# Feed-forward weight scaling: per-block dequantisation of the gate and up weights moved from GpSimd to ScalarE, with new counts on its semaphore

A Trainium2 kernel in raw Bass, reviewed for correctness before it was run.

## The reference

~~~python
import numpy as np
import jax
import jax.numpy as jnp
def _softmax(x, axis=-1):
    return jax.nn.softmax(x, axis=axis)
def _gelu(x):
    return jax.nn.gelu(x, approximate=True)
def _silu(x):
    return jax.nn.silu(x)
def _sigmoid(x):
    return jax.nn.sigmoid(x)
def _layernorm(x, axis=-1, eps=1e-05):
    m = jnp.mean(x, axis=axis, keepdims=True)
    v = jnp.var(x, axis=axis, keepdims=True)
    return (x - m) / jnp.sqrt(v + eps)
def _scatter_add(tgt, idx, src, axis=0):
    return tgt.at[idx].add(src)
def _segment_sum(src, seg, n):
    return jax.ops.segment_sum(src, seg, n)
kernel_name = 'mk_decoder_postln_d1_seqx_r4_838ca9'
def setup_inputs(seed: int=0):
    np.random.seed(seed)
    _w = jnp.asarray
    def _rec_inputs():
        import jax
        import jax.numpy as jnp
        _rk = jax.random.key(seed)
        x = -0.0005207 + 1.001 * jax.random.normal(jax.random.fold_in(_rk, 1), (2, 512, 1024), jnp.float32)
        _lenS = 512 - jax.random.randint(jax.random.fold_in(_rk, 7), (2,), 0, max(1, 512 // 4) + 1, jnp.int32)
        _lenS2 = 1024 - jax.random.randint(jax.random.fold_in(_rk, 8), (2,), 0, max(1, 1024 // 4) + 1, jnp.int32)
        _ctx_4096P = jax.random.normal(jax.random.fold_in(_rk, 11), (2, 16, 1024), jnp.float32)
        _ctx_4096c = jax.random.dirichlet(jax.random.fold_in(_rk, 511), 0.3 * jnp.ones((16,), jnp.float32), (2, 1024))
        _ctx_4096t = jnp.einsum('bsk,bkd->bsd', _ctx_4096c, _ctx_4096P)
        _ctx_4096t = _ctx_4096t * jax.lax.rsqrt(jnp.mean(jnp.square(_ctx_4096t)) + 1e-12) * 0.953939
        ctx_4096 = -0.00010331 + 0.999899 * (_ctx_4096t + 0.3 * jax.random.normal(jax.random.fold_in(_rk, 611), (2, 1024, 1024), jnp.float32))
        return (x, ctx_4096)
    x, ctx_4096 = _rec_inputs()
    def _L0_attn_setup():
        import jax, jax.numpy as jnp
        import numpy as np
        from jax import lax
        H = 1024
        DIN = 2048
        N = 16
        K = 4
        R = 64
        B_SZ = 2
        L = 512
        EPS = 1e-06
        def rmsnorm(x, w):
            return x * lax.rsqrt(jnp.mean(x * x, axis=-1, keepdims=True) + EPS) * w
        def _selective_scan(x, dt, A, Bm, Cm):
            xT = jnp.transpose(x, (2, 0, 1))
            dtT = jnp.transpose(dt, (2, 0, 1))
            BT = jnp.transpose(Bm, (2, 0, 1))
            CT = jnp.transpose(Cm, (2, 0, 1))
            def step(h, inp):
                x_t, dt_t, B_t, C_t = inp
                dA = jnp.exp(dt_t[..., None] * A)
                dBx = dt_t[..., None] * B_t[:, None, :] * x_t[..., None]
                h = dA * h + dBx
                y = jnp.einsum('bdn,bn->bd', h, C_t)
                return (h, y)
            h0 = jnp.zeros((x.shape[0], x.shape[1], A.shape[1]), dtype=x.dtype)
            _, ys = lax.scan(step, h0, (xT, dtT, BT, CT))
            return jnp.transpose(ys, (1, 2, 0))
        key = jax.random.key(seed)
        ks = jax.random.split(key, 8)
        hidden_states = jax.random.normal(ks[0], (B_SZ, L, H), dtype=jnp.float32)
        s = 0.02
        in_proj_w = jax.random.normal(ks[1], (H, 2 * DIN), dtype=jnp.float32) * s
        conv_w = jax.random.normal(ks[2], (DIN, K), dtype=jnp.float32) * 0.2
        conv_b = jax.random.normal(ks[3], (DIN,), dtype=jnp.float32) * 0.02
        x_proj_w = jax.random.normal(ks[4], (R + 2 * N, DIN), dtype=jnp.float32) * s
        dt_proj_w = jax.random.normal(ks[5], (DIN, R), dtype=jnp.float32) * s
        dt_bias = jax.random.normal(ks[6], (DIN,), dtype=jnp.float32) * 0.5 - 4.0
        A_log = jnp.log(jnp.broadcast_to(jnp.arange(1, N + 1, dtype=jnp.float32)[None, :], (DIN, N)))
        D_param = jnp.ones((DIN,), dtype=jnp.float32)
        out_proj_w = jax.random.normal(ks[7], (H, DIN), dtype=jnp.float32) * s
        dt_ln_w = jnp.ones((R,), dtype=jnp.float32)
        B_ln_w = jnp.ones((N,), dtype=jnp.float32)
        C_ln_w = jnp.ones((N,), dtype=jnp.float32)
        return dict(hidden_states=hidden_states, in_proj_w=in_proj_w, conv_w=conv_w, conv_b=conv_b, x_proj_w=x_proj_w, dt_proj_w=dt_proj_w, dt_bias=dt_bias, A_log=A_log, D_param=D_param, out_proj_w=out_proj_w, dt_ln_w=dt_ln_w, B_ln_w=B_ln_w, C_ln_w=C_ln_w)
    _L0_attn_all = _L0_attn_setup()
    _L0_attn_in = {k: v for k, v in _L0_attn_all.items() if k in ('in_proj_w', 'conv_w', 'conv_b', 'x_proj_w', 'dt_proj_w', 'dt_bias', 'A_log', 'D_param', 'out_proj_w', 'dt_ln_w', 'B_ln_w', 'C_ln_w')}
    del _L0_attn_all
    def _L0_xattn_setup():
        import jax, jax.numpy as jnp
        import numpy as np
        B, Q, D = (8, 64, 1024)
        CTX = 1024
        H, KV, HD = (16, 4, 96)
        G = H // KV
        key = jax.random.key(seed)
        ks = jax.random.split(key, 6)
        s = 0.02
        return {'latents': jax.random.normal(ks[0], (B, Q, D), jnp.float32), 'context': jax.random.normal(ks[1], (B, CTX, D), jnp.float32), 'Wq': jax.random.normal(ks[2], (H * HD, D), jnp.float32) * s, 'Wk': jax.random.normal(ks[3], (KV * HD, D), jnp.float32) * s, 'Wv': jax.random.normal(ks[4], (KV * HD, D), jnp.float32) * s, 'Wo': jax.random.normal(ks[5], (D, H * HD), jnp.float32) * s}
    _L0_xattn_all = _L0_xattn_setup()
    _L0_xattn_in = {k: v for k, v in _L0_xattn_all.items() if k in ('Wq', 'Wk', 'Wv', 'Wo')}
    del _L0_xattn_all
    def _L0_ffn_setup():
        import jax, jax.numpy as jnp
        import numpy as np
        BS = 128
        FP8_MAX = 448.0
        def act_quant(x):
            T, K = x.shape
            xb = x.reshape(T, K // BS, BS)
            amax = jnp.max(jnp.abs(xb), axis=-1)
            scale = amax / FP8_MAX + 1e-12
            xq = (xb / scale[:, :, None]).reshape(T, K)
            return (xq, scale)
        def linear_dsv3(x, wq, w_scale):
            T, K = x.shape
            N = wq.shape[0]
            xq, xs = act_quant(x)
            xdq = (xq.reshape(T, K // BS, BS) * xs[:, :, None]).reshape(T, K)
            wdq = (wq.reshape(N // BS, BS, K // BS, BS) * w_scale[:, None, :, None]).reshape(N, K)
            return xdq @ wdq.T
        key = jax.random.key(seed)
        ks = jax.random.split(key, 4)
        DIM, INTER = (1024, 3584)
        def make_qweight(k, n, m):
            w = jax.random.normal(k, (n, m), dtype=jnp.float32) * 0.02
            wb = w.reshape(n // BS, BS, m // BS, BS)
            amax = jnp.max(jnp.abs(wb), axis=(1, 3))
            scale = amax / FP8_MAX + 1e-12
            wq = (wb / scale[:, None, :, None]).reshape(n, m)
            return (wq, scale)
        x = jax.random.normal(ks[0], (2, 256, DIM), dtype=jnp.float32)
        w1, w1_scale = make_qweight(ks[1], INTER, DIM)
        w3, w3_scale = make_qweight(ks[2], INTER, DIM)
        w2, w2_scale = make_qweight(ks[3], DIM, INTER)
        return {'x': x, 'w1': w1, 'w1_scale': w1_scale, 'w3': w3, 'w3_scale': w3_scale, 'w2': w2, 'w2_scale': w2_scale}
    _L0_ffn_all = _L0_ffn_setup()
    _L0_ffn_in = {k: v for k, v in _L0_ffn_all.items() if k in ('w1', 'w1_scale', 'w3', 'w3_scale', 'w2', 'w2_scale')}
    del _L0_ffn_all
    return {'x': x, 'ctx_4096': ctx_4096, 'L0_attn_in_proj_w': _L0_attn_in['in_proj_w'], 'L0_attn_conv_w': _L0_attn_in['conv_w'], 'L0_attn_conv_b': _L0_attn_in['conv_b'], 'L0_attn_x_proj_w': _L0_attn_in['x_proj_w'], 'L0_attn_dt_proj_w': _L0_attn_in['dt_proj_w'], 'L0_attn_dt_bias': _L0_attn_in['dt_bias'], 'L0_attn_A_log': _L0_attn_in['A_log'], 'L0_attn_D_param': _L0_attn_in['D_param'], 'L0_attn_out_proj_w': _L0_attn_in['out_proj_w'], 'L0_attn_dt_ln_w': _L0_attn_in['dt_ln_w'], 'L0_attn_B_ln_w': _L0_attn_in['B_ln_w'], 'L0_attn_C_ln_w': _L0_attn_in['C_ln_w'], 'L0_xattn_Wq': _L0_xattn_in['Wq'], 'L0_xattn_Wk': _L0_xattn_in['Wk'], 'L0_xattn_Wv': _L0_xattn_in['Wv'], 'L0_xattn_Wo': _L0_xattn_in['Wo'], 'L0_ffn_w1': _L0_ffn_in['w1'], 'L0_ffn_w1_scale': _L0_ffn_in['w1_scale'], 'L0_ffn_w3': _L0_ffn_in['w3'], 'L0_ffn_w3_scale': _L0_ffn_in['w3_scale'], 'L0_ffn_w2': _L0_ffn_in['w2'], 'L0_ffn_w2_scale': _L0_ffn_in['w2_scale']}
def reference(x, ctx_4096, L0_attn_in_proj_w, L0_attn_conv_w, L0_attn_conv_b, L0_attn_x_proj_w, L0_attn_dt_proj_w, L0_attn_dt_bias, L0_attn_A_log, L0_attn_D_param, L0_attn_out_proj_w, L0_attn_dt_ln_w, L0_attn_B_ln_w, L0_attn_C_ln_w, L0_xattn_Wq, L0_xattn_Wk, L0_xattn_Wv, L0_xattn_Wo, L0_ffn_w1, L0_ffn_w1_scale, L0_ffn_w3, L0_ffn_w3_scale, L0_ffn_w2, L0_ffn_w2_scale):
    import jax
    import jax.numpy as jnp
    def _L0_attn_ref(hidden_states, in_proj_w, conv_w, conv_b, x_proj_w, dt_proj_w, dt_bias, A_log, D_param, out_proj_w, dt_ln_w, B_ln_w, C_ln_w):
        import jax, jax.numpy as jnp
        import numpy as np
        from jax import lax
        H = 1024
        DIN = 2048
        N = 16
        K = 4
        R = 64
        B_SZ = 2
        L = 512
        EPS = 1e-06
        def rmsnorm(x, w):
            return x * lax.rsqrt(jnp.mean(x * x, axis=-1, keepdims=True) + EPS) * w
        def _selective_scan(x, dt, A, Bm, Cm):
            xT = jnp.transpose(x, (2, 0, 1))
            dtT = jnp.transpose(dt, (2, 0, 1))
            BT = jnp.transpose(Bm, (2, 0, 1))
            CT = jnp.transpose(Cm, (2, 0, 1))
            def step(h, inp):
                x_t, dt_t, B_t, C_t = inp
                dA = jnp.exp(dt_t[..., None] * A)
                dBx = dt_t[..., None] * B_t[:, None, :] * x_t[..., None]
                h = dA * h + dBx
                y = jnp.einsum('bdn,bn->bd', h, C_t)
                return (h, y)
            h0 = jnp.zeros((x.shape[0], x.shape[1], A.shape[1]), dtype=x.dtype)
            _, ys = lax.scan(step, h0, (xT, dtT, BT, CT))
            return jnp.transpose(ys, (1, 2, 0))
        proj = hidden_states @ in_proj_w
        x, z = jnp.split(proj, 2, axis=-1)
        x = jnp.transpose(x, (0, 2, 1))
        z = jnp.transpose(z, (0, 2, 1))
        Lq = x.shape[-1]
        xp = jnp.pad(x, ((0, 0), (0, 0), (K - 1, 0)))
        xc = conv_b[None, :, None]
        for k in range(K):
            xc = xc + conv_w[None, :, k:k + 1] * xp[:, :, k:k + Lq]
        xc = jax.nn.silu(xc)
        ssm_p = jnp.einsum('bdl,ed->ble', xc, x_proj_w)
        dt_r = rmsnorm(ssm_p[..., :R], dt_ln_w)
        Bm = rmsnorm(ssm_p[..., R:R + N], B_ln_w)
        Cm = rmsnorm(ssm_p[..., R + N:], C_ln_w)
        dt = jnp.einsum('blr,dr->bdl', dt_r, dt_proj_w)
        dt = jax.nn.softplus(dt + dt_bias[None, :, None])
        A = -jnp.exp(A_log)
        Bm = jnp.transpose(Bm, (0, 2, 1))
        Cm = jnp.transpose(Cm, (0, 2, 1))
        ys = _selective_scan(xc, dt, A, Bm, Cm)
        y = (ys + D_param[None, :, None] * xc) * jax.nn.silu(z)
        return jnp.einsum('bdl,hd->blh', y, out_proj_w)
    def _L0_xattn_ref(latents, context, Wq, Wk, Wv, Wo):
        import jax, jax.numpy as jnp
        import numpy as np
        B, Q, D = (8, 64, 1024)
        CTX = 1024
        H, KV, HD = (16, 4, 96)
        G = H // KV
        b, q_len, _ = latents.shape
        hidden = jnp.concatenate([context, latents], axis=1)
        s_len = hidden.shape[1]
        q = (latents @ Wq.T).reshape(b, q_len, H, HD)
        k = (hidden @ Wk.T).reshape(b, s_len, KV, HD)
        v = (hidden @ Wv.T).reshape(b, s_len, KV, HD)
        q = q.transpose(0, 2, 1, 3).reshape(b, KV, G, q_len, HD)
        k = k.transpose(0, 2, 1, 3)
        v = v.transpose(0, 2, 1, 3)
        scale = 1.0 / jnp.sqrt(jnp.asarray(HD, q.dtype))
        scores = jnp.einsum('bkgqd,bksd->bkgqs', q, k) * scale
        attn = jax.nn.softmax(scores.astype(jnp.float32), axis=-1).astype(q.dtype)
        out = jnp.einsum('bkgqs,bksd->bkgqd', attn, v)
        out = out.reshape(b, H, q_len, HD).transpose(0, 2, 1, 3).reshape(b, q_len, H * HD)
        return out @ Wo.T
    def _L0_ffn_ref(x, w1, w1_scale, w3, w3_scale, w2, w2_scale):
        import jax, jax.numpy as jnp
        import numpy as np
        BS = 128
        FP8_MAX = 448.0
        def act_quant(x):
            T, K = x.shape
            xb = x.reshape(T, K // BS, BS)
            amax = jnp.max(jnp.abs(xb), axis=-1)
            scale = amax / FP8_MAX + 1e-12
            xq = (xb / scale[:, :, None]).reshape(T, K)
            return (xq, scale)
        def linear_dsv3(x, wq, w_scale):
            T, K = x.shape
            N = wq.shape[0]
            xq, xs = act_quant(x)
            xdq = (xq.reshape(T, K // BS, BS) * xs[:, :, None]).reshape(T, K)
            wdq = (wq.reshape(N // BS, BS, K // BS, BS) * w_scale[:, None, :, None]).reshape(N, K)
            return xdq @ wdq.T
        B, S, D = x.shape
        xf = x.reshape(-1, D)
        g = linear_dsv3(xf, w1, w1_scale)
        u = linear_dsv3(xf, w3, w3_scale)
        h = jax.nn.silu(g) * u
        y = linear_dsv3(h, w2, w2_scale)
        return y.reshape(B, S, D)
    x = _layernorm(x + _L0_attn_ref(x, L0_attn_in_proj_w, L0_attn_conv_w, L0_attn_conv_b, L0_attn_x_proj_w, L0_attn_dt_proj_w, L0_attn_dt_bias, L0_attn_A_log, L0_attn_D_param, L0_attn_out_proj_w, L0_attn_dt_ln_w, L0_attn_B_ln_w, L0_attn_C_ln_w), axis=-1)
    x = _layernorm(x + _L0_xattn_ref(x, ctx_4096, L0_xattn_Wq, L0_xattn_Wk, L0_xattn_Wv, L0_xattn_Wo), axis=-1)
    x = _layernorm(x + _L0_ffn_ref(x, L0_ffn_w1, L0_ffn_w1_scale, L0_ffn_w3, L0_ffn_w3_scale, L0_ffn_w2, L0_ffn_w2_scale), axis=-1)
    return x
_drawn_inputs = setup_inputs
def setup_inputs(seed=0):
    import zlib
    import numpy as np
    out = dict(_drawn_inputs(seed))
    spreads = {'L0_attn_D_param': (1.0, 0.6),
     'L0_attn_dt_ln_w': (1.0, 0.6),
     'L0_attn_B_ln_w': (1.0, 0.6),
     'L0_attn_C_ln_w': (1.0, 0.6)}
    factors = {'L0_attn_conv_b': 8.0,
     'L0_attn_x_proj_w': 4.076,
     'L0_attn_dt_proj_w': 8.0,
     'L0_attn_dt_bias': 8.0,
     'L0_attn_A_log': 7.41,
     'L0_ffn_w1_scale': 2.839}
    for name, (base, spread) in spreads.items():
        noise = np.random.default_rng([zlib.crc32(name.encode()), seed]).standard_normal(out[name].shape)
        drawn = base * np.exp(spread * noise) if base else spread * noise
        out[name] = jnp.asarray(drawn.astype(out[name].dtype))
    for name, factor in factors.items():
        out[name] = (out[name] * factor).astype(out[name].dtype)
    return out
~~~

## The kernel before

This version passed the check below.

Parts that the change does not touch are left out, as marked.

~~~python
from collections import namedtuple
from collections import namedtuple
from contextlib import ExitStack
import numpy as np
import concourse.bass as bass
from concourse import mybir
F32 = mybir.dt.float32
F32R = mybir.dt.float32r
ALU = mybir.AluOpType
ACT = mybir.ActivationFunctionType
AX_X = mybir.AxisListType.X
P = 128
B, L, H = 2, 512, 1024
TOK = B * L
HT = H // P
DIN, NS, R, KC = 2048, 16, 64, 4
IT = DIN // P
E = R + 2 * NS
ZN = IT - 2
CTX = 1024
NH, KV, HD = 16, 4, 96
G = NH // KV
S = CTX + L
ST = S // P
QT = L // P
FF = 3584
FT = FF // P
RMS_EPS, LN_EPS = 1e-6, 1e-5
BASE = 16640
TOP = 229344
LINE = 512
class Phase:
    def __init__(self, nc):
        self.nc, self.banks, self.sems = nc, ExitStack(), []
    def bank(self, name, shape):
        return self.banks.enter_context(self.nc.psum_tensor(name, shape, F32))
    def sem(self, name):
        self.sems.append(self.nc.alloc_semaphore(name))
        return self.sems[-1]
    def release(self):
# ... lines 41 to 47 left out
        for s in self.sems:
            self.nc.release_semaphore(s)
# ... lines 50 to 73 left out
class OutputSteps:
    AHEAD, ROUNDED = 2, 1
# ... lines 76 to 107 left out
    def product(self, pool, n):
        s = n % 2
        pool.wait_ge(self.silu_done, n + 1)
        self.nc.gpsimd.tensor_tensor(self.a[s][:], self.a[s][:], self.gate[s][:], ALU.mult).then_inc(self.gated, 1)
    def round(self, act, n):
        s = n % 2
# ... lines 114 to 125 left out
class FirstLoads:
    FROM, KT, KH = 112 * 1024, NH * HD // P, NH * HD // P // 2
    HEAD = B * NH - 6
# ... lines 129 to 141 left out
def mamba_in(nc, res, d, ps_all, scan):
# ... lines 143 to 145 left out
    NT = 2 * IT - ZN
    ND = 4
# ... lines 148 to 199 left out
    XP_LAST = IT + 1
# ... lines 201 to 251 left out
    def scalar(act):
# ... lines 253 to 288 left out
        def exponentials(i):
# ... lines 290 to 293 left out
            act.wait_ge(abs_done, i + 1)
            nc.scalar.activation(ee[i % ND][:], ee[i % ND][:], ACT.Exp, scale=-1.0).then_inc(e_done, 1)
        def logarithm(i):
            act.wait_ge(e_done, i + 1)
# ... lines 298 to 314 left out
    def vector(dve):
# ... lines 316 to 331 left out
        with dve.Fori(0, IT // 2) as j:
            for s in range(2):
# ... lines 334 to 341 left out
                nc.vector.tensor_scalar(acc[s][:], xz[s][:, :, 0:L], cw[:, m, 0:1], cb[:, bass.ds(m, 1)],
                                        ALU.mult, ALU.add).then_inc(conv_step, 1)
                for t in range(1, KC):
                    a, o = (acc, pre) if t % 2 else (pre, acc)
                    dve.wait_ge(conv_step, 4 * m + t)
                    nc.vector.scalar_tensor_tensor(o[s][:], xz[s][:, :, t:t + L], cw[:, m, t:t + 1], a[s][:],
                                                   ALU.mult, ALU.add).then_inc(conv_step, 1)
                dve.wait_ge(xc_hi_done, m + 1)
                nc.vector.tensor_tensor(xc_lo[s][:], xc4[:, :, m, :], f32(xc_hi[s][:]),
# ... lines 351 to 357 left out
        dve.wait_ge(rr_done, 1)
        nc.vector.scalar_tensor_tensor(dtr[0:R], ssm[0:R], lnw[0:R, 0:1], sq[0:R], ALU.mult, ALU.mult).then_inc(n_done, 1)
        nc.vector.scalar_tensor_tensor(bcn, bcn, lnw[R:E, 0:1], sq[R:E], ALU.mult, ALU.mult).then_inc(bc_done, 1)
        dve.wait_ge(left, NT + 1)
        for i in range(IT):
# ... lines 363 to 376 left out
    def gpsimd(pool):
# ... lines 378 to 384 left out
        for i in range(IT):
# ... lines 386 to 390 left out
            if i >= 2:
                pool.wait_ge(u_st[i % 2], 16 * (i // 2))
            nc.gpsimd.tensor_tensor(uu[i % 2][:], dd[i % ND][:], xc4[:, :, i, :], ALU.mult).then_inc(u_done, 1)
    def tensor(pe):
        def main(m, s, between=None, at=0):
# ... lines 396 to 442 left out
def mamba_scan(nc, res, d, ps_all, steps):
    def sem(n):
        return res.sem("scan_" + n)
    NIT = B * IT
    CG = 4
    CW = P // CG
    NB = NS // CG
    NK = NS // 2
    NP = NK * NIT
    SL, SG, SA = 4, 4, 3
    NSUM = NP // 2
    KW = KV * HD
    KF = KW // P
    TOKS = 256
    NCH = B * CTX // TOKS
    CV = TOKS // P
    NZ = B * ZN
    PLAN = [[("k", 0, 8), ("v", 0, 8), ("k", 1, 8), ("v", 1, 8), ("k", 2, 8)]]
# ... lines 461 to 474 left out
    KV_END = max(ENDS["k", KF * NCH - 1], ENDS["v", CV * NCH - 1])
    GI = KV_END // NB + 1
    GN = 4
    GATE_FIRST, GATE_EVERY = 2 * ENDS["z", ZN - 1] + 14, 12
    ZC = 2
# ... lines 480 to 532 left out
    BY_POOL = (0, NK // 2)
    FEWER = range(GI + 2, GI + 5)
    BEHIND = SL - 1
    EARLY = 3
# ... lines 537 to 569 left out
    def product(pool, n):
# ... lines 571 to 578 left out
        nc.gpsimd.tensor_tensor(dbx[n % SL][:].rearrange("p (h l) -> p h l", h=2), u[it % 2][:, c:c + 2],
                                b_bc[b][:, k // 2].unsqueeze(1).to_broadcast([P, 2, L]),
                                ALU.mult).then_inc(dbx_ready, 1)
    def sync(sp, before, free_early):
        def store(it):
# ... lines 584 to 635 left out
    def scalar(act, before):
        def diagonal(it):
            nc.scalar.activation(d_diag[it % 2][:], ident[:], ACT.Copy, scale=d_p[:, it % IT:it % IT + 1]).then_inc(diag_done, 1)
        def store_keys(q):
            c, i = divmod(q, KF)
# ... lines 641 to 677 left out
        def silu(g):
            act.wait_ge(zs_ld, 16 * (g + 1))
            nc.scalar.activation(zs[:], zs[:], ACT.Silu).then_inc(zs_done, 1)
        def after(it):
            act.wait_ge(summed, CG * NB * (it + 1))
            act.wait_ge(y_st[it % 2], 16 * (it // 2))
# ... lines 684 to 692 left out
        act.wait_ge(a_exp_done, 1)
        nc.scalar.activation(a_neg[:], a_exp[:], ACT.Copy, scale=-1.0).then_inc(a_done, 1)
        act.wait_ge(a_done, 1)
        diagonal(0)
        for n in range(NP):
# ... lines 698 to 719 left out
            for h in range(2):
                c = 2 * (k % 2) + h
                e = 2 * k + h
                nc.scalar.activation(at[:, h * L + h:(h + 1) * L], dt[it % 2][:, c, h:L], ACT.Exp,
                                     scale=a_neg[:, it % IT, e:e + 1]).then_inc(a_ready, 1)
            nc.scalar.activation(at[:, L:L + 1], ident[:, 0:1], ACT.Copy, scale=0.0).then_inc(a_ready, 1)
        for n in range(steps.AHEAD):
            steps.silu(act, n)
# ... lines 728 to 733 left out
    def vector(dve):
        def times_c(n):
# ... lines 736 to 738 left out
            nc.vector.tensor_tensor(g[n % SG][:].rearrange("p (h l) -> p h l", h=2),
                                    ps_a[n % SA].rearrange("p (h l) -> p h l", h=2),
                                    c_bc[n // (NP // B)][:, n % NK // 2].unsqueeze(1).to_broadcast([P, 2, L]),
                                    ALU.mult).then_inc(g_ready, 1)
        for n in range(NP):
            dve.wait_ge(dbx_ready, n + 1)
# ... lines 745 to 747 left out
            out = g[n % SG] if by_pool(n) else ps_a[n % SA]
            nc.vector.tensor_tensor_scan(out[:], ps_a[n % SA], dbx[n % SL][:], 0.0, ALU.mult, ALU.add).then_inc(scanned, 1)
            if n and not by_pool(n - 1):
                if n % (NP // B) == 2:
# ... lines 752 to 756 left out
    def gpsimd(pool):
        def times_c(n):
# ... lines 759 to 762 left out
            nc.gpsimd.tensor_tensor(v, v, c_bc[b][:, n % NK // 2].unsqueeze(1).to_broadcast([P, 2, L]),
                                    ALU.mult).then_inc(g_pool, 1)
        def gate(i):
            pool.wait_ge(ya_ld[i // GN], 16)
            pool.wait_ge(zs_done, i // GN + 1)
            nc.gpsimd.tensor_tensor(ya[:, i], ya[:, i], zs[:, i % GN], ALU.mult).then_inc(ya_done, 1)
        for n in range(NP):
            if n >= EARLY:
# ... lines 771 to 873 left out
class Norm:
# ... lines 875 to 899 left out
    def add(self, dve, m):
        dve.wait_ge(self.set, 2)
        dve.wait_ge(self.total_done, m)
        self.nc.vector.tensor_tensor(self.total[:], self.total[:], self.tile(m), ALU.add).then_inc(self.total_done, 1)
# ... lines 904 to 916 left out
    def center_tile(self, dve, m):
        dve.wait_ge(self.mean_done, 1)
        self.nc.vector.tensor_tensor(self.tile(m), self.tile(m), self.ps_mean, ALU.subtract).then_inc(self.c_done, 1)
# ... lines 920 to 941 left out
    def squares(self, act, tiles):
        for m in tiles:
# ... lines 944 to 946 left out
            self.nc.scalar.activation(self.sq[m % 2][:], self.tile(m), ACT.Square).then_inc(self.sq_done, 1)
# ... lines 948 to 956 left out
    def scale_tile(self, dve, m):
        self.nc.vector.tensor_tensor(self.tile(m), self.tile(m), self.rstd[:], ALU.mult).then_inc(self.out_done, 1)
    def scale(self, dve):
        self.invert(dve)
        for m in range(self.by_vector):
            self.scale_tile(dve, m)
    def pool(self, pool):
        pool.wait_ge(self.rstd_done, 1)
        pool.wait_ge(self.c_done, HT)
        for m in range(self.by_vector, HT):
            self.nc.gpsimd.tensor_tensor(self.tile(m), self.tile(m), self.rstd[:], ALU.mult).then_inc(self.out_pool, 1)
# ... lines 968 to 983 left out
def project_norm_qkv(nc, res, d, ps, heads, steps):
# ... lines 985 to 987 left out
    KT = IT
    NSTEP = KT
    KW = KV * HD
    KF = KW // P
    QF = NH * HD // P
    VT = L // P
# ... lines 994 to 1084 left out
    def scalar(act):
# ... lines 1086 to 1099 left out
        def values(b, i):
# ... lines 1101 to 1103 left out
            if n >= 2:
                act.wait_ge(v_st[n % 2], 16 * (n // 2))
            nc.scalar.activation(vb[n % 2][:], ps_v[:, n % 2, 0:KW], ACT.Copy, scale=rstd_col[b][:, i:i + 1]).then_inc(vb_done, 1)
            act.wait_ge(vb_done, n + 1)
            act.dma_start(d["v"][b, :, :, CTX // P + i].rearrange("g p d -> p g d"),
# ... lines 1109 to 1142 left out
    def vector(dve):
# ... lines 1144 to 1174 left out
        def keys(b):
            dve.wait_ge(rstd_done, b + 1)
            for i in range(KF):
                dve.wait_ge(k_mm, KF * b + i + 1)
                if b:
                    dve.wait_ge(k_st, 16 * KF * b)
                nc.vector.tensor_tensor(kb[i][:], rstd[b][:], ps_k[:, i], ALU.mult).then_inc(kb_done, 1)
        def split_wq(m):
            dve.wait_ge(wq_hi_done, m + 1)
            nc.vector.tensor_tensor(wq_lo[m % 2][:], wq[m % 2][:], f32(wq_hi[m % 2][:]), ALU.subtract).then_inc(wq_lo_done, 1)
        def query(m):
            if m >= 2:
                dve.wait_ge(q_st[m % 2], 16 * (m // 2))
            for b in range(B):
                dve.wait_ge(q_mm, B * m + b + 1)
                nc.vector.tensor_tensor(qb[m % 2][:, b], rstd[b][:], ps_q[:, m % 2, b], ALU.mult).then_inc(qb_done, 1)
        nc.vector.memset(mean_w[:], 1.0 / H).then_inc(const_set, 1)
        nc.vector.memset(eps[:, 0:1], LN_EPS).then_inc(const_set, 1)
# ... lines 1193 to 1226 left out
    def gpsimd(pool):
        def add_squares(b):
            for m in range(1, HT):
# ... lines 1230 to 1232 left out
                nc.gpsimd.tensor_tensor(sq_total[b][:], sq_total[b][:], sq[m % 2][:], ALU.add).then_inc(sq_used[b], 1)
        def scale(b):
            pool.wait_ge(rstd_done, b + 1)
            pool.wait_ge(h_lo_done[b], HT)
            pool.wait_ge(sq_done[b], HT)
            for m in range(HT):
                nc.gpsimd.tensor_tensor(one(b, m), one(b, m), rstd[b][:], ALU.mult).then_inc(x1_done, 1)
        for n in range(steps.AHEAD, NSTEP):
            steps.product(pool, n)
# ... lines 1242 to 1332 left out
def attention(nc, res, d, ps, attn, ahead):
    def sem(n):
        return res.sem("at_" + n)
    NHD = B * NH
    NW = B * KV
    SCALE = 1.0 / float(HD) ** 0.5
    NSL = 6
    NQ = 4
    LAG = 4
# ... lines 1342 to 1363 left out
    NB = S // L
# ... lines 1365 to 1377 left out
    SET, POOL_SET = 10, 5
    Q_SET = 4
    SPLIT_AT = ((1, 4), (1, 7), (1, 10), (2, 1), (2, 4), (2, 9))
    MAX_AT = (0, 2, 5, 7)
# ... lines 1382 to 1455 left out
    def scalar(act):
        for hd in range(NHD):
            w, g = divmod(hd, G)
            for t in range(ST):
                n = ST * hd + t
                act.wait_ge(s_mm, n + 1)
                if n >= NSL:
                    act.wait_ge(p_lo_done, n - NSL + 1)
                nc.scalar.activation(p[t % NSL][:], ps_s[t % 2], ACT.Exp, scale=SCALE).then_inc(exp_done, 1)
                act.wait_ge(exp_done, n + 1)
                if n >= NSL:
# ... lines 1467 to 1516 left out
    def divide(dve, hd):
# ... lines 1518 to 1520 left out
        for c in range(0, HD, NB1):
            nc.vector.tensor_tensor(on[hd % 2][c:c + NB1], ps_o[hd % 2][c:c + NB1], rs[HD:P], ALU.mult).then_inc(on_done, 1)
    def last_reciprocals(dve):
        reciprocals(dve, NHD - 1)
# ... lines 1525 to 1625 left out
def heads_and_feed_forward(nc, res, d, steps, carried, attn, out, ahead):
# ... lines 1627 to 1630 left out
    with nc.Block() as block:
        @block.sync
        def _(sp):
            nonlocal forward
            first.sync(sp)
            heads.sync(sp, lambda: (early.release(), carried.release()))
            forward = attention_out_feed_forward(nc, res, d, ps, heads, attn, out, ahead)
            forward.sync(sp)
        @block.scalar
        def _(act):
            first.scalar(act)
            heads.scalar(act)
            forward.scalar(act)
        @block.vector
        def _(dve):
            first.vector(dve)
            heads.vector(dve)
            forward.vector(dve)
        @block.gpsimd
        def _(pool):
            first.gpsimd(pool)
            heads.gpsimd(pool)
            forward.gpsimd(pool)
        @block.tensor
        def _(pe):
            first.tensor(pe)
            heads.tensor(pe, lambda t: first.banks_free(pe, t))
            forward.tensor(pe)
def attention_out_feed_forward(nc, res, d, ps, heads, attn, out, ahead):
    KT = NH * HD // P
    KH = KT // 2
    NLB = 2 * HT
    HK = HT // 2
    NJ = FT // 2
    NM = 7
    NW, NX = 8, 4
# ... lines 1667 to 1670 left out
    a_hi, a_lo = zip(*((attn_at(f"a_hi{b}", [P, KT, L], F32R), attn_at(f"a_lo{b}", [P, KT, L], F32R)) for b in range(B)))
    x_hi, x_lo, x_at = [None] * NM, [None] * NM, [0] * NM
    for q in (0, 5, 1, 2, 3, 4, 6):
        x_at[q] = sb.at
# ... lines 1675 to 1701 left out
    w_hi, w_lo = [], []
    for s in range(NW):
        if s == NW - 1:
            wo_at = Arena(nc, "ff_wo", sb.at)
        w_hi.append(sb(f"w_hi{s}", [P, HK, P], F32R))
# ... lines 1707 to 1712 left out
    down_at = Arena(nc, "ff_down", sb.at)
    raw = [sb(f"raw{s}", [P, 2, HT, P]) for s in range(2)]
    ar, hr = ([down_at(f"{n}{s}", [P, L]) for s in range(NX)] for n in ("ar", "hr"))
    assert down_at.at <= sb.at
    scales = [sb(f"scale{n}", [P, FT * HT]) for n in range(3)]
    mean_w2, eps2 = sb("mean_w2", [P, P]), sb("eps2", [P, 2])
    ps_o = [ps[:, s] for s in range(2)]
# ... lines 1720 to 1726 left out
    RING = (2, 3, 0, 1, 4, 5)
    banks = [RING[n] for n in (0, 1, 2, 3, 4, 5, 0, 2, 0, 2, 1, 0, 3, 1)]
    first = len(order)
    order += [(h, q) for h in range(2, 2 * NJ) for q in range(NM)]
    NP = len(order)
    banks += [RING[n % 6] for n in range(first, NP)]
    at = {hq: n for n, hq in enumerate(order)}
    sums = [sum(q in (1, 2, 3, 4) for _, q in order[:n + 1]) for n in range(NP)]
    ND = NM * NJ
    pieces = [(q, k) for q in (0, 5, 1, 2, 3, 4, 6) for k in range(HK)]
    piece = {qk: n for n, qk in enumerate(pieces)}
    sets = ((0, 1, 2, 6), (3, 4, 5, 7))
    def raw_wo(n):
        return wo[n % 2] if n else ahead.wo
    def x_block(q, k):
        half, b = {0: (0, 0), 1: (0, 0), 2: (0, 0), 3: (1, 1), 4: (0, 1), 5: (1, 0), 6: (1, 0)}[q]
        return y[:, HK * half + k, b * L:(b + 1) * L]
    def bank(h, q):
        return ps[:, banks[at[h, q]]]
    def kept_p0(h):
        return u3 if h == 1 else p0
    def left(h, q):
        e, c = {0: (0, 0), 5: (0, 1), 6: (1, 1)}.get(q, (None, None))
        return bank_s(h) if e is None else raw[h % 2][:, e, HK * c:HK * (c + 1)]
    a_ld = [sem(f"a_ld{i}") for i in range(KT // 2)]
    wo_ld = [sem(f"wo_ld{s}") for s in range(2)]
    v_ld = [sem(f"v_ld{i}") for i in range(HK)]
    a_hi_done, a_lo_done = sem("a_hi_done"), sem("a_lo_done")
    wo_hi_done, wo_lo_done, wo_used = sem("wo_hi_done"), sem("wo_lo_done"), sem("wo_used")
    v_done, sc_ld = sem("v_done"), sem("sc_ld")
    x_hi_done, x_lo_done, xt_done = sem("x_hi_done"), sem("x_lo_done"), sem("xt_done")
    x_st = [sem(f"x_st{i}") for i in range(3)]
    raw_ld = [sem(f"raw_ld{s}") for s in range(2)]
    ws_done, s_done, w_hi_done, w_lo_done, mm = sem("ws_done"), sem("s_done"), sem("w_hi_done"), sem("w_lo_done"), sem("mm")
    p0_done, u2_done, u3_done, u4_done = sem("p0_done"), sem("u2_done"), sem("u3_done"), sem("u4_done")
    c11_done, c12_done, c21_done, c22_done = sem("c11_done"), sem("c12_done"), sem("c21_done"), sem("c22_done")
    sg11_done, sg12_done, sg21_done, sg22_done = sem("sg11_done"), sem("sg12_done"), sem("sg21_done"), sem("sg22_done")
    h11_done, h12_done, h21_done, h22_done = sem("h11_done"), sem("h12_done"), sem("h21_done"), sem("h22_done")
    t_done, h_st, t_st = sem("t_done"), sem("h_st"), sem("t_st")
    w2_ld, w2s_done, v_sum, ac_st = sem("w2_ld"), sem("w2s_done"), sem("v_sum"), sem("ac_st")
# ... lines 1767 to 1781 left out
    def sync(sp):
# ... lines 1783 to 1791 left out
        def load_raw(h):
            if h >= 2:
                sp.wait_ge(w_lo_done, at[h - 2, 6] + 1)
            for e in range(2):
                sp.dma_start(raw[h % 2][:, e], d[("w_1", "w_3")[h % 2]][2 * (h // 2) + e]).then_inc(raw_ld[h % 2], 16)
        def store_x(i, m, b):
            sp.dma_start(d["x2"][m, :, b * L:(b + 1) * L].rearrange("m p t -> p m t"),
                         y[:, m, b * L:(b + 1) * L]).then_inc(x_st[i], 16)
        def load_w2(j):
            if j:
                sp.wait_ge(ac_st, 16 * NM * j)
            else:
                sp.wait_ge(x_lo_done, len(pieces))
# ... lines 1805 to 1855 left out
        for n, name in enumerate(("s_1", "s_3", "s_2")):
            sp.dma_start(scales[n][:], d[name].partition_broadcast(P)).then_inc(sc_ld, 16)
        for n in range(NLB, NLB + 2):
            load_wo(n)
# ... lines 1860 to 1870 left out
        for j in range(NJ):
# ... lines 1872 to 1882 left out
            if j:
                store_w2(j)
        sp.wait_ge(ac_st, 16 * NM * NJ)
        sp.wait_ge(h_st, 48 * (NJ - 1))
        sp.wait_ge(w_lo_done, NP)
# ... lines 1888 to 1906 left out
    def scalar(act):
# ... lines 1908 to 1912 left out
                act.wait_ge(ahead.wo_ld, 32)
            nc.scalar.activation(wo_hi[n % 2][:], raw_wo(n)[:], ACT.Copy).then_inc(wo_hi_done, 1)
        def split_a(b, pair):
            c = slice(2 * pair, 2 * pair + 2)
            if b:
                act.wait_ge(a_ld[pair], 16)
            else:
                act.wait_ge(ahead.a_ld, 16)
            nc.scalar.activation(a_hi[b][:, c], a_raw[b][:, c], ACT.Copy).then_inc(a_hi_done, 1)
        def round_x(q, wait, ks=range(HK)):
            for k in ks:
                wait(q, k)
                nc.scalar.activation(x_hi[q][:, k], x_block(q, k), ACT.Copy).then_inc(x_hi_done, 1)
        def x_ready(q, k):
            half, b = {0: (0, 0), 5: (1, 0), 3: (1, 1)}[q]
            ln_x[b].wait_tile(act, HK * half + k)
        def t_ready(q, k):
            act.wait_ge(xt_done, HK * (1, 2, 4, 6).index(q) + k + 1)
        def round_w(n):
            h, q = order[n]
            if n >= NW:
                act.wait_ge(mm, n - NW + 1)
            elif n == NW - 1:
                act.wait_ge(wo_used, B * NLB)
            else:
                act.wait_ge(a_lo_done, KT)
            if q in (1, 2, 3, 4):
                act.wait_ge(s_done, sums[n])
            else:
                act.wait_ge(ws_done, h + 1)
            nc.scalar.activation(w_hi[n % NW][:], left(h, q), ACT.Copy).then_inc(w_hi_done, 1)
        def keep_p0(h):
            act.wait_ge(mm, at[h, 0] + 1)
            if h >= 2:
                act.wait_ge(c11_done, h)
                act.wait_ge(u2_done, h)
            nc.scalar.activation(kept_p0(h)[:], bank(h, 0), ACT.Copy).then_inc(p0_done, 1)
        def silu(h, q, i, ready, done):
            j = h // 2
            act.wait_ge(ready, h + 1)
            if j:
                act.wait_ge(h_st, 48 * j)
                act.wait_ge(t_done, 4 * j)
            else:
                act.wait_ge(x_lo_done, len(pieces))
                for s in x_st:
                    act.wait_ge(s, 16)
            nc.scalar.activation(hb[i][:], bank(h, q), ACT.Silu).then_inc(done, 1)
        def round_down(n):
            act.wait_ge(ar_ld[n % NX], 16 * (n // NX + 1))
            act.wait_ge(mm, NP + n - NW + 1)
            nc.scalar.activation(w_hi[(NP + n) % NW][:].rearrange("p k m -> p (k m)"), ar[n % NX][:],
                                 ACT.Copy).then_inc(w_hi_done, 1)
            act.wait_ge(hr_ld[n % NX], 16 * (n // NX + 1))
# ... lines 1967 to 1988 left out
        split_a(0, 2)
        split_wo(1)
        heads.values_done(act)
        for i in range(3, KT // 2):
            split_a(0, i)
        for n in range(2, NLB + 2):
            split_wo(n)
            if n in (9, 13, 17):
                i = (9, 13, 17).index(n)
                split_a(1, 2 * i)
                split_a(1, 2 * i + 1)
        ln_x[0].table(act)
        for n in range(2, NLB):
            if n == 14:
                round_x(0, x_ready, range(2))
            if n == 15:
                round_x(5, x_ready, range(2))
            split_wo(NLB + n)
            if 3 <= n < 3 + HT:
                ln_x[0].squares(act, [n - 3])
            if 6 <= n < 6 + NW - 1:
                round_w(n - 6)
            if n == 3 + HT + 1:
                ln_x[0].root(act)
            if n == 14:
                round_x(0, x_ready, range(2, HK))
            if n == 15:
                round_x(5, x_ready, range(2, HK))
        ln_x[1].squares(act, range(HT))
        round_w(7)
        keep_p0(0)
        ln_x[1].root(act)
        keep_p0(1)
        round_x(1, t_ready)
        round_w(8)
        round_x(2, t_ready)
        round_w(9)
        round_x(3, x_ready)
        round_w(10)
        round_x(4, t_ready)
        round_w(11)
        round_x(6, t_ready)
        round_w(12)
        round_w(13)
        for n, (h, q) in enumerate(order):
            if h >= 2 and q == 0:
                keep_p0(h)
            if first <= n + NW < NP:
                round_w(n + NW)
            if n >= NP - NX:
                round_down(n + NX - NP)
            if h % 2 == 0:
                if q == 3:
                    silu(h, 3, 1, c12_done, sg12_done)
                elif q == 4:
                    silu(h, 1, 3, c22_done, sg22_done)
                elif q == 5:
                    silu(h, 5, 0, c11_done, sg11_done)
                elif q == 6:
                    silu(h, 6, 2, c21_done, sg21_done)
        act.wait_ge(const2, 2)
        nc.scalar.activation(eps2[:, 1:2], eps2[:, 0:1], ACT.Sqrt).then_inc(const2, 1)
        for n in range(ND):
            if n + NX < ND:
                round_down(n + NX)
            if n == NJ - 1:
                act.wait_ge(mm, NP + NJ)
                act.wait_ge(ac_st, 16 * NM * NJ)
                for i in range(HK):
                    nc.scalar.activation(v[i][:], ps[:, sets[0][i]], ACT.Copy).then_inc(du_done, 1)
# ... lines 2059 to 2073 left out
    def vector(dve):
# ... lines 2075 to 2077 left out
        def add_o(b, m):
            dve.wait_ge(wo_used, NLB * b + 2 * m + 2)
            c = ln_x[b].tile(m)
            nc.vector.tensor_tensor(c, c, ps_o[m % 2].unsqueeze(1), ALU.add).then_inc(v_done, 1)
            dve.wait_ge(v_done, HT * b + m + 1)
            ln_x[b].add(dve, m)
        def split_a(b, pair):
            c = slice(2 * pair, 2 * pair + 2)
            dve.wait_ge(a_hi_done, KT // 2 * b + pair + 1)
            nc.vector.tensor_tensor(a_lo[b][:, c], a_raw[b][:, c], f32(a_hi[b][:, c]), ALU.subtract).then_inc(a_lo_done, 1)
        def rest_x(q):
            for k in range(HK):
                dve.wait_ge(x_hi_done, piece[q, k] + 1)
                nc.vector.tensor_tensor(x_lo[q][:, k], x_block(q, k), f32(x_hi[q][:, k]), ALU.subtract).then_inc(x_lo_done, 1)
        def sum_x(q, of, than):
            for k in range(HK):
                nc.vector.tensor_tensor(x_block(q, k), of(k), than(k), ALU.subtract).then_inc(xt_done, 1)
        def x(half, b):
            return lambda k: y[:, HK * half + k, b * L:(b + 1) * L]
        def sum_w(n):
            if n >= NP or order[n][1] not in (1, 2, 3, 4):
                return
            h, q = order[n]
            r, s = raw[h % 2], bank_s(h)
            a11, a12, a21, a22 = (r[:, e, HK * c:HK * (c + 1)] for e in range(2) for c in range(2))
            dve.wait_ge(ws_done, h + 1)
            if q > 1:
                dve.wait_ge(w_lo_done, at[h, q - 1] + 1)
            elif h >= 2:
                dve.wait_ge(w_lo_done, at[h - 2, 4] + 1)
            of, op, than = {1: (a21, ALU.add, a22), 2: (s, ALU.subtract, a11), 3: (a12, ALU.subtract, s),
                            4: (a11, ALU.subtract, a21)}[q]
            nc.vector.tensor_tensor(s, of, than, op).then_inc(s_done, 1)
        def rest_w(n):
            h, q = order[n]
            dve.wait_ge(w_hi_done, n + 1)
            nc.vector.tensor_tensor(w_lo[n % NW][:], left(h, q), f32(w_hi[n % NW][:]), ALU.subtract).then_inc(w_lo_done, 1)
            sum_w(n + 1)
        def add_u2(h):
            dve.wait_ge(mm, at[h, 2] + 1)
            dve.wait_ge(p0_done, h + 1)
            nc.vector.tensor_tensor(u2[h % 2][:], bank(h, 2), kept_p0(h)[:], ALU.add).then_inc(u2_done, 1)
            dve.wait_ge(u2_done, h + 1)
            nc.vector.tensor_tensor(u4[h % 2][:], bank(h, 1), u2[h % 2][:], ALU.add).then_inc(u4_done, 1)
# ... lines 2122 to 2139 left out
        def product(h, q, i, silu_done, ready, done):
            dve.wait_ge(silu_done, h // 2 + 1)
            dve.wait_ge(ready, h + 1)
            nc.vector.tensor_tensor(hb[i][:], hb[i][:], bank(h, q), ALU.mult).then_inc(done, 1)
        def sum_h(j, i, of, than):
            if j:
# ... lines 2146 to 2150 left out
        def rest_down(n):
            dve.wait_ge(w_hi_done, NP + n + 1)
            s = (NP + n) % NW
            nc.vector.tensor_tensor(w_lo[s][:].rearrange("p k m -> p (k m)"), ar[n % NX][:],
                                    f32(w_hi[s][:]).rearrange("p k m -> p (k m)"), ALU.subtract).then_inc(w_lo_done, 1)
# ... lines 2156 to 2206 left out
        SCALED = {13: range(0, 2), 14: range(2, 6), 15: range(6, HT)}
# ... lines 2208 to 2218 left out
        for n in range(2, NLB):
# ... lines 2220 to 2224 left out
            if n % 2:
                add_o(1, n // 2 - 1)
            if 6 <= n < 6 + NW - 1:
                rest_w(n - 6)
            if n == 4 + HT:
# ... lines 2230 to 2268 left out
        for n, (h, q) in enumerate(order):
# ... lines 2270 to 2288 left out
            elif q == 6:
                add_21(h)
                if up:
# ... lines 2292 to 2298 left out
                    sum_h(j, 3, hb[2], tt[1])
            if first <= n + NW < NP:
                rest_w(n + NW)
            if n >= NP - NX:
                rest_down(n + NX - NP)
        for n in range(ND):
            r, k = divmod(n, NJ)
            if k == NJ - 1 and 0 < r < NM - 1:
                take(r)
            if n + NX < ND:
                rest_down(n + NX)
            if r == NM - 1 and 2 <= k < 6:
                for m in range(2 * (k - 2), 2 * (k - 2) + 2):
                    center(1, m, sets[1][0])
# ... lines 2313 to 2318 left out
            dve.wait_ge(y21_done, HK + i + 1)
            dve.wait_ge(tot_done[0], HK - 1 + i)
            nc.vector.tensor_tensor(total[0][:], total[0][:], y_tile(HK + i, 0), ALU.add).then_inc(tot_done[0], 1)
        for i in range(2):
            dve.wait_ge(mean_done[0], i + 1)
            for m in range(HT):
                t = y_tile(m, 0)[:, halves[i]]
                nc.vector.tensor_tensor(t, t, ps[:, mean_bank[i], halves[i]], ALU.subtract).then_inc(cen_done[0], 1)
        for i in range(2):
            dve.wait_ge(std_done[0], i + 1)
            nc.vector.reciprocal(rstd2[0][:, halves[i]], total[0][:, halves[i]]).then_inc(rstd_done[0], 1)
        dve.wait_ge(rstd_done[0], 2)
        dve.wait_ge(cen_done[0], 2 * HT)
        dve.wait_ge(sq_done[0], 2 * HT)
        for m in range(HT):
            t = y_tile(m, 0)[:, halves[1]]
            nc.vector.tensor_tensor(t, t, rstd2[0][:, halves[1]], ALU.mult).then_inc(out_done[0], 1)
    def gpsimd(pool):
        def scale_w(h):
            pool.wait_ge(raw_ld[h % 2], 32 * (h // 2 + 1))
            r = raw[h % 2][:].rearrange("p e k m -> p (e k) m")
            c = scales[h % 2][:, 2 * HT * (h // 2):2 * HT * (h // 2 + 1)].unsqueeze(2).to_broadcast([P, 2 * HT, P])
            nc.gpsimd.tensor_tensor(r, r, c, ALU.mult).then_inc(ws_done, 1)
        def scale_w2(j):
            pool.wait_ge(w2_ld, 16 * (j + 1))
            r = w2[:].rearrange("p e (c m) -> p (e c) m", m=P)
            c = scales[2][:, 2 * HT * j:2 * HT * (j + 1)].unsqueeze(2).to_broadcast([P, 2 * HT, P])
            nc.gpsimd.tensor_tensor(r, r, c, ALU.mult).then_inc(w2s_done, 1)
        def sum_w2(j, i):
            a11, a12, a21, a22 = (w2[:, e, L * c:L * (c + 1)] for c in range(2) for e in range(2))
            if i == 0:
                pool.wait_ge(w2s_done, j + 1)
            if i in (1, 2):
                pool.wait_ge(v_sum, 4 * j + i)
            if j:
                pool.wait_ge(ac_st, 16 * NM * j)
            of, op, than = ((a21, ALU.add, a22), (v[0][:], ALU.subtract, a11), (a12, ALU.subtract, v[1][:]),
                            (a11, ALU.subtract, a21))[i]
            nc.gpsimd.tensor_tensor(v[i][:], of, than, op).then_inc(v_sum, 1)
        def add_u(m, b, done):
            t = y_tile(m, b)
            nc.gpsimd.tensor_tensor(t, t, v[m % HK][:], ALU.add).then_inc(done, 1)
        def add_total(b, m):
            if m > 1:
                pool.wait_ge(tot_done[b], m - 1)
            of = y_tile(0, b) if m == 1 else total[b][:]
            nc.gpsimd.tensor_tensor(total[b][:], of, y_tile(m, b), ALU.add).then_inc(tot_done[b], 1)
        pool.wait_ge(sc_ld, 48)
        for h in range(2):
            scale_w(h)
        ln_x[0].pool(pool)
        for j in range(NJ):
            if j < NJ - 1:
                scale_w(2 * j + 2)
            if j == 0:
                scale_w(3)
            scale_w2(j)
            for i in range(4):
                sum_w2(j, i)
            if 0 < j < NJ - 1:
                scale_w(2 * j + 3)
        pool.wait_ge(y_ld, 16)
        for m in range(HK):
            pool.wait_ge(du_done, m + 1)
            add_u(m, 0, y11_done)
        for m in range(HK):
            pool.wait_ge(du_done, HK + m + 1)
            pool.wait_ge(y12_done, m + 1)
            add_u(m, 1, y12_done)
        for m in range(HK):
            pool.wait_ge(du_done, 2 * HK + m + 1)
            pool.wait_ge(y22_done, m + 1)
            add_u(HK + m, 1, y22_done)
        for m in range(1, HT):
            if m < HK:
                pool.wait_ge(y12_done, 2 * HK + m + 1)
            else:
                pool.wait_ge(y22_done, m + 1)
            add_total(1, m)
# ... lines 2398 to 2409 left out
        for m in range(HT):
            nc.gpsimd.tensor_tensor(y_tile(m, 1), y_tile(m, 1), rstd2[1][:], ALU.mult).then_inc(out_done[1], 1)
        pool.wait_ge(rstd_done[0], 1)
        pool.wait_ge(sq_done[0], HT)
        for m in range(HT):
            t = y_tile(m, 0)[:, halves[0]]
            nc.gpsimd.tensor_tensor(t, t, rstd2[0][:, halves[0]], ALU.mult).then_inc(out_pool, 1)
    def tensor(pe):
        def product_o(b, m, s):
# ... lines 2419 to 2441 left out
        def product(n):
# ... lines 2443 to 2445 left out
            for k in range(HK):
                if h < 2:
                    pe.wait_ge(x_lo_done, piece[q, k] + 1)
                last = three_passes(nc, bank(h, q), w_hi[n % NW][:, k], w_lo[n % NW][:, k], x_hi[q][:, k], x_lo[q][:, k],
                                    k == 0, k == HK - 1)
                if n == 0 and k == 1:
                    ln_x[1].mean(pe)
            last.then_inc(mm, 1)
        def down(n, i):
            r, k = divmod(n, NJ)
            return three_passes(nc, ps[:, sets[r % 2][i]], w_hi[(NP + n) % NW][:, i], w_lo[(NP + n) % NW][:, i],
                                hs_hi[n % NX][:], hs_lo[n % NX][:], k == 0, k == NJ - 1)
        def down_ready(n):
# ... lines 2459 to 2480 left out
        for n in range(ND - NX):
            r, k = divmod(n, NJ)
            if k == 0 and r >= 2:
                done, count = ((du_done, HK), (y12_done, HK), (du_done, 2 * HK), (y12_done, 3 * HK), (du_done, 3 * HK))[r - 2]
# ... lines 2485 to 2488 left out
            last.then_inc(mm, 1)
            if r == NM - 1 and k == 1:
                pe.wait_ge(const2, 3)
                pe.wait_ge(tot_done[1], HT - 1)
                pe.wait_ge(y11_done, 2 * HK)
                nc.tensor.matmul(ps[:, sets[1][0]], mean_w2[:], total[1][:], start=True, stop=True).then_inc(mean_done[1], 1)
            if r == NM - 1 and k == 9:
                pe.wait_ge(sq_used[1], HT - 1)
                nc.tensor.matmul(ps[:, sets[1][1]], mean_w2[:], total_sq[1][:], start=True, stop=True).then_inc(var_done[1], 1)
# ... lines 2498 to 2515 left out
def decoder_layer(nc, d):
    for name, shape in (("bc", [B, 2 * NS, L]), ("o", [HT, P, L]), ("z", [B * IT, P, L]), ("xc", [B * IT, P, L]), ("dt", [B * IT, P, L]), ("u", [B * IT, P, L]),
                        ("y", [B * IT, P, L]), ("x1", [HT, P, TOK]),
                        ("q", [B, NH * HD, L]), ("k", [B, KV * HD, S]), ("v", [B, KV, P, ST, HD]), ("attn", [B * NH, HD, L]), ("x2", [HT, P, TOK]), ("ac", [7, FT // 2, P, L]), ("hc", [7, FT // 2, P, L])):
        d[name] = nc.dram_tensor(name, shape, F32, kind="Internal").ap()
# ... lines 2521 to 2532 left out
def kernel(**inputs):
# ... lines 2534 to 2544 left out
    arrays = {
# ... lines 2546 to 2570 left out
        "sel": np.tile(np.eye(P // 4, dtype=np.float32), (4, 1)),
# ... lines 2572 to 2575 left out
    d = {n[3:]: nc.dram_tensor(n, v.shape, F32, kind="ExternalInput").ap() for n, v in arrays.items()}
    d["out"] = nc.dram_tensor("out", (HT, P, TOK), F32, kind="ExternalOutput").ap()
# ... lines 2578 to 2581 left out
~~~

## The change

The block scales of `w_1` and `w_3` were applied on GpSimd with one large `tensor_tensor` per half-step `h`. They are now applied on ScalarE as sixteen `[P, P]` Copy activations per `h`, each with a per-partition `scale` column. `ws_done` therefore counts blocks, so `round_w` can start a quarter as soon as its four blocks are scaled, with the threshold given by `scaled(h, q)`. The blocks are spread between the existing ScalarE steps one `h` ahead of use, which leaves GpSimd to the `w_2` scaling and its sums.

~~~diff
--- before.py
+++ after.py
@@ -1744,8 +1744,10 @@
     def bank(h, q):
         return ps[:, banks[at[h, q]]]
     def kept_p0(h):
         return u3 if h == 1 else p0
+    def scaled(h, q):
+        return 2 * HT * h + {0: HK, 5: HT}.get(q, 2 * HT)
     def left(h, q):
         e, c = {0: (0, 0), 5: (0, 1), 6: (1, 1)}.get(q, (None, None))
         return bank_s(h) if e is None else raw[h % 2][:, e, HK * c:HK * (c + 1)]
     a_ld = [sem(f"a_ld{i}") for i in range(KT // 2)]
@@ -1927,8 +1929,15 @@
             half, b = {0: (0, 0), 5: (1, 0), 3: (1, 1)}[q]
             ln_x[b].wait_tile(act, HK * half + k)
         def t_ready(q, k):
             act.wait_ge(xt_done, HK * (1, 2, 4, 6).index(q) + k + 1)
+        def scale_w(h, blocks):
+            act.wait_ge(sc_ld, 48)
+            act.wait_ge(raw_ld[h % 2], 32 * (h // 2 + 1))
+            for n in blocks:
+                r = raw[h % 2][:, n // HT, n % HT]
+                c = 2 * HT * (h // 2) + n
+                nc.scalar.activation(r, r, ACT.Copy, scale=scales[h % 2][:, c:c + 1]).then_inc(ws_done, 1)
         def round_w(n):
             h, q = order[n]
             if n >= NW:
                 act.wait_ge(mm, n - NW + 1)
@@ -1938,9 +1947,9 @@
                 act.wait_ge(a_lo_done, KT)
             if q in (1, 2, 3, 4):
                 act.wait_ge(s_done, sums[n])
             else:
-                act.wait_ge(ws_done, h + 1)
+                act.wait_ge(ws_done, scaled(h, q))
             nc.scalar.activation(w_hi[n % NW][:], left(h, q), ACT.Copy).then_inc(w_hi_done, 1)
         def keep_p0(h):
             act.wait_ge(mm, at[h, 0] + 1)
             if h >= 2:
@@ -2003,8 +2012,12 @@
                 round_x(0, x_ready, range(2))
             if n == 15:
                 round_x(5, x_ready, range(2))
             split_wo(NLB + n)
+            if 2 <= n < 6:
+                scale_w(0, range(4 * (n - 2), 4 * (n - 1)))
+            if 7 <= n < 11:
+                scale_w(1, range(4 * (n - 7), 4 * (n - 6)))
             if 3 <= n < 3 + HT:
                 ln_x[0].squares(act, [n - 3])
             if 6 <= n < 6 + NW - 1:
                 round_w(n - 6)
@@ -2033,9 +2046,16 @@
         for n, (h, q) in enumerate(order):
             if h >= 2 and q == 0:
                 keep_p0(h)
             if first <= n + NW < NP:
+                after, next_q = divmod(n + NW - first, NM)
+                if n + NW == first:
+                    scale_w(2, range(4))
+                if next_q >= 3 and after + 3 < 2 * NJ:
+                    scale_w(after + 3, range(4 * (next_q - 3), 4 * (next_q - 2)))
                 round_w(n + NW)
+                if n + NW == first:
+                    scale_w(2, range(4, 2 * HT))
             if n >= NP - NX:
                 round_down(n + NX - NP)
             if h % 2 == 0:
                 if q == 3:
@@ -2099,9 +2119,9 @@
                 return
             h, q = order[n]
             r, s = raw[h % 2], bank_s(h)
             a11, a12, a21, a22 = (r[:, e, HK * c:HK * (c + 1)] for e in range(2) for c in range(2))
-            dve.wait_ge(ws_done, h + 1)
+            dve.wait_ge(ws_done, scaled(h, q))
             if q > 1:
                 dve.wait_ge(w_lo_done, at[h, q - 1] + 1)
             elif h >= 2:
                 dve.wait_ge(w_lo_done, at[h - 2, 4] + 1)
@@ -2333,13 +2353,8 @@
         for m in range(HT):
             t = y_tile(m, 0)[:, halves[1]]
             nc.vector.tensor_tensor(t, t, rstd2[0][:, halves[1]], ALU.mult).then_inc(out_done[0], 1)
     def gpsimd(pool):
-        def scale_w(h):
-            pool.wait_ge(raw_ld[h % 2], 32 * (h // 2 + 1))
-            r = raw[h % 2][:].rearrange("p e k m -> p (e k) m")
-            c = scales[h % 2][:, 2 * HT * (h // 2):2 * HT * (h // 2 + 1)].unsqueeze(2).to_broadcast([P, 2 * HT, P])
-            nc.gpsimd.tensor_tensor(r, r, c, ALU.mult).then_inc(ws_done, 1)
         def scale_w2(j):
             pool.wait_ge(w2_ld, 16 * (j + 1))
             r = w2[:].rearrange("p e (c m) -> p (e c) m", m=P)
             c = scales[2][:, 2 * HT * j:2 * HT * (j + 1)].unsqueeze(2).to_broadcast([P, 2 * HT, P])
@@ -2363,21 +2378,13 @@
                 pool.wait_ge(tot_done[b], m - 1)
             of = y_tile(0, b) if m == 1 else total[b][:]
             nc.gpsimd.tensor_tensor(total[b][:], of, y_tile(m, b), ALU.add).then_inc(tot_done[b], 1)
         pool.wait_ge(sc_ld, 48)
-        for h in range(2):
-            scale_w(h)
         ln_x[0].pool(pool)
         for j in range(NJ):
-            if j < NJ - 1:
-                scale_w(2 * j + 2)
-            if j == 0:
-                scale_w(3)
             scale_w2(j)
             for i in range(4):
                 sum_w2(j, i)
-            if 0 < j < NJ - 1:
-                scale_w(2 * j + 3)
         pool.wait_ge(y_ld, 16)
         for m in range(HK):
             pool.wait_ge(du_done, m + 1)
             add_u(m, 0, y11_done)
~~~

## The check

The check is the build for the chip, then a run in the instruction-level simulator with its race detector on. The run must end, and the outputs must be finite and agree with the reference within bounds. The ways it can end:

A. it passes
B. a data race: two accesses to the same memory (SBUF, PSUM or DRAM) that nothing orders, a PSUM bank conflict among them
C. a semaphore race: a wait that different increments can meet, or an increment or clear that is not ordered with a wait and can change what the wait sees
D. deadlock or hang: instructions wait on each other for ever, whether the build finds the cycle, the simulator stops, or the run times out
E. NaN or inf turns up in an output or on the way
F. wrong values: finite, but they differ from the reference by more than the check allows
G. a read of memory that was never written or still holds another tile's data, or an access out of bounds
H. the build refuses the kernel: no space, an operand or instruction that the hardware rules do not allow, or a check of the builder such as low-precision accumulation
I. the chip stops the program with an error

## The review, before the run

**Indices.** The old code viewed `raw` as `(e k) m` and used scale column `16*(h//2) + e*8 + k`. The new code uses `raw[h % 2][:, n // HT, n % HT]` with column `2*HT*(h//2) + n`, which is the same map. A Copy with an AP `scale` already appears in this kernel (`rstd_col[b][:, i:i + 1]`), as does an in-place activation. All operands are fp32 and each element gets one multiply, so numerics hold.

**Thresholds.** `left(h, 0)` is blocks 0–3, `left(h, 5)` is 4–7 and `left(h, 6)` is 12–15. `scaled` gives 16h+4, 16h+8 and 16h+16. The sums read all four quarters and wait for 16h+16. Only ScalarE increments `ws_done`, in ascending `h` and block, so a count identifies its blocks.

**First sixteen steps.**
- `h=0` is scaled at n=2..5, so 16 is reached before `round_w(0)` at n=6.
- `h=1` is scaled at n=7..10, giving 20, 24, 28 and 32.
- `order` is partly hidden. The bank list, `kept_p0` and the order of `round_x` indicate that products 0–3 are q 0 and 5 of both halves.
- The tightest placement is (1,0) at n=7, which needs 20 and has 20. (1,5) at n=8 needs 24 and has 24. The first `h=1` sum needs 32, reached at n=10 before `round_w(4)`.

**Main loop.**
- At n=6, n+NW=14=`first`. Four blocks bring the count to 36, exactly `scaled(2, 0)`. The other twelve follow `round_w(14)` and reach 48 before ScalarE waits on `s_done` for product 15, so VectorE's `sum_w(15)` is released.
- Afterwards `next_q` 3..6 scales `after+3` in four batches. `after` 0..24 covers h 3..27 exactly once. Each `h` is complete before `round_w` of `(h-1, 6)`.

**Reuse of `raw`.** `load_raw(h)` waits for `w_lo_done` of `(h-2, 6)`. That VectorE instruction waited for `w_hi_done`, and its `round_w` waited for all sixteen blocks. Scaling writes, ScalarE reads and VectorE reads therefore all precede the next DMA. The scaling itself waits for `raw_ld` 32*(h//2+1), two DMAs per load. `ar` and `hr`, which lie over `raw`, come after `w_lo_done >= NP`. ScalarE waits for `sc_ld` 48, the full total.

**Deadlock through the load queue.** ScalarE now waits for `raw(h)` at loop step `(h-2, 2)` instead of `(h-2, 6)`. For h=2j+3, `load_raw` needs `w_lo_done` of `(2j+1, 6)`, which VectorE reaches at step `(2j, 5)`, four steps before ScalarE's wait at `(2j+1, 2)`. The final `h_st >= 48*(NJ-1)` suggests that the loop stores group j-1 in trip j. Those products finish at `(2j-1, 6)`, before ScalarE's `(2j, 2)`. `raw(3)` is wanted at n=9 and its condition is `w_lo_done >= at[1,6]+1`, at most 14, met before the loop.

**Least trusted.** The sync order around `load_raw(0)` is hidden. `scale_w(0)` now blocks ScalarE at n=2, before `split_wo(19)`. If `raw(0)` were issued behind `load_wo(21)`, ScalarE and sync would wait on each other. The load needs no wait of its own for h<2, and the scales are issued before `load_wo(16)`, so an early issue is likely.

**GpSimd's lost waits.** `scale_w2(0)` no longer follows `raw_ld` for h=2 and 3. It still follows `w2_ld`, whose load waits for `x_lo_done` of all pieces. `sum_w2` keeps its `ac_st` and `v_sum` waits. `ln_x[0].pool` has its own semaphores. A hidden alias of `v` could have leaned on the old order, but nothing shown does.

**Names and space.** `scaled`, `after` and `next_q` collide with nothing shown. No tile or semaphore is added.

A 0.83, B 0.04, C 0.01, D 0.08, E 0.005, F 0.015, G 0.005, H 0.01, I 0.005

Forecast: A.

## The result

The version passed the check. It also gave the right result on a Trainium2 chip.

## Which parts matter

Each of these was run through the same check:

- the change without its part at lines 2037 to 2103 (from `round_w(n + NW)`) of the kernel before: deadlocked ("DeadlockException: Deadlock detected! / simulate(): machine quiescent with 8 timeline(s) still parked — deadlock: /   core 0 I-12419: parked on SemWait { wait: SyncWait { sync_type: semaphore, id: 144, ant_name: Some("ff_ws_done"), wait_mode: sem_ge_imm, wait_value: Some(36), wait_reg: None }, receive_overhead_ns: 8 }")
- the change without its part at lines 2337 to 2341 (from `def scale_w(h):`) of the kernel before: passed the check

## Why

**What the runs show.** The whole change passes, and it gave the right result on a chip. Two runs left out one part each.

**The count at the start of the main loop.** `ws_done` counts blocks, and only ScalarE's `scale_w` raises it. In the earlier ScalarE loop, `range(4 * (n - 2), 4 * (n - 1))` at n=2..5 gives 16. `range(4 * (n - 7), 4 * (n - 6))` at n=7..10 brings it to 32. The list behind `banks` has 14 entries, so `first` is 14 and `n + NW == first` holds at n=6. There `scale_w(2, range(4))` raises the count to 36, and `round_w(14)`, which is (2, 0), waits for `scaled(2, 0)` = 16·2 + 4 = 36.

The run without lines 2037 to 2103 lost the main-loop calls of `scale_w` and VectorE's new threshold, and it deadlocked on `"ff_ws_done"` with value 36.
- **Waiter:** `act.wait_ge(ws_done, scaled(h, q))` inside `round_w(14)`. VectorE's restored waits are `h + 1`, at most 28, so 36 can only be this one.
- **Holder:** the remaining increments all come earlier in ScalarE's own order and end at 32. GpSimd's calls were gone too, so no later instruction on any engine could raise the count.

The margin is zero. With `scale_w(2, range(4))` moved behind `round_w(n + NW)`, ScalarE would wait for its own later work (not run).

**The other twelve blocks of h=2.** They follow `round_w(14)` and bring the count to 48. `sum_w(15)` waits for `scaled(2, 1)` = 48, and no ScalarE wait on `s_done` stands in between.

**Later halves.** For the half h that `round_w(n + NW)` rounds, `after` is h - 2, so `scale_w(after + 3, ...)` at `next_q` 3..6 prepares the next half in four batches of four. `after` 0..24 covers h=3..27 once each. `scaled(3, 0)` = 52 is wanted at `after` = 1, when the count already stands at 64.

**Reads by VectorE.** The sums read all four quarters, and q in 1..4 gives 16h + 16. With `ws_done, h + 1` kept, the sums of h=2 would wait for 3, which the first blocks of h=0 already meet, so they could read unscaled blocks (not run by itself). The run that dropped this line also dropped the scaling calls, so its deadlock does not separate the two.

**Reuse of `raw`.** `load_raw` waits for `w_lo_done` up to `at[h - 2, 6] + 1`. VectorE's subtract for that product follows `w_hi_done`, whose activation followed all sixteen blocks. The in-place multiplies and both engines' reads therefore precede the next DMA; for h = 0 and 1 this also takes q = 6 to come after their sums in the part of `order` that is left out. The other direction is `act.wait_ge(raw_ld[h % 2], 32 * (h // 2 + 1))`, two DMAs of 16 per load.

**The definition on GpSimd.** The run that kept GpSimd's `def scale_w(h):` passed, as a function without a caller should. Keeping its calls would scale blocks twice and raise the count from a second engine (not run).

**Not settled.** `order` for the first fourteen products and the place of `load_raw(0)` in the sync stream are left out. The pass shows that ScalarE's new wait at n=2 is met; the printed lines do not show by what margin. No timing is given, so nothing says whether the move made the kernel faster.

## On a chip

The chip run closes the question of values for the inputs used there; it does not prove every relative timing of the engines, and no speed is given for either version. One thing specific to the chip, an activation missing from the active table set, should not arise from the added Copy activations: the Trainium skill, page "ScalarE: Activation LUTs", says that cheap functions such as copy are in every set, so they need no set of their own beside Silu.

## The review in hindsight

The forecast was right. The deciding step was the count at n=6: "Four blocks bring the count to 36, exactly `scaled(2, 0)`". The run without the main-loop scaling stopped on a wait for just that value.

The next step, that the remaining twelve blocks come after `round_w(14)` yet before ScalarE waits for a sum of h=2, closed another way in which ScalarE and VectorE could block each other.

The largest remaining doubt, `load_raw(0)` against `load_wo(21)`, rested on lines left out, as the review said under "Least trusted"; deadlock as a whole was given 0.08. The pass shows that those two did not block each other. The review also marked the opening of `order` as inferred, which it is. No real flaw shows in its counts.

## What to carry to other kernels

When work moves onto the engine that also waits for it, write down the count at each of that engine's own waits in program order: here 36 was needed and 36 was there, and without the calls behind it the kernel deadlocked. When a semaphore changes its unit, from one per step to one per block, find every wait on it on every engine, since an old small threshold is met too early. A definition left without callers issues no instruction, though it can hide another of the same name; compare the calls and the thresholds.
